# A change to a kernel

A Trainium2 kernel in Tile for eight cores. Each change is traced through the code before it is run; then its result is given, and at the end why.

## The inputs

From the reference program:

~~~python
kernel_name = 'mk_recurrent_d1_jaxref_r4_b4a310'
~~~

The reference program's inputs, by name, type and shape, before any split over the cores:

~~~text
L0_attn_x: bfloat16 [8, 512, 512]
L0_attn_Wq: bfloat16 [512, 512]
L0_attn_Wk: bfloat16 [512, 512]
L0_attn_Wv: bfloat16 [512, 512]
L0_attn_Wo: bfloat16 [512, 512]
L0_ffn_w_fc: bfloat16 [2048, 512]
L0_ffn_w_proj: bfloat16 [512, 2048]
~~~

## The kernel

This version passes the check below.

~~~python
import math
import ml_dtypes
import numpy as np
from concourse import bass, mybir
from concourse.libnrt import PhysicalAddress, get_dma_mask_from_physical, logical_to_physical_core_id
BF = mybir.dt.bfloat16
F32 = mybir.dt.float32
ALU = mybir.AluOpType
ACTF = mybir.ActivationFunctionType
AX = mybir.AxisListType
CORES = ("core_a", "core_b", "hbm")
def input_shard_spec():
    return {
        "L0_attn_x": (CORES, None, None),
        "L0_attn_Wk": (("core_a", "core_b"), "hbm"),
        "L0_attn_Wv": (CORES, None),
        "L0_attn_Wo": (CORES, None),
        "L0_ffn_w_fc": (CORES, None),
        "L0_ffn_w_proj": (None, CORES),
    }
def _consts():
    p = np.arange(128)
    t = np.arange(512)
    j = (p % 32) // 2
    inv = np.exp(-math.log(10000.0) * (2.0 * j) / 32.0)
    ang = t[None, :] * inv[:, None]
    sign = np.where(p % 2 == 0, -1.0, 1.0)[:, None]
    table = np.concatenate([np.cos(ang), np.sin(ang) * sign], axis=1)
    return np.eye(128).astype(ml_dtypes.bfloat16), table.astype(ml_dtypes.bfloat16)
def kernel(tc, ins, outs):
    nc = tc.nc
    out = outs[0]
    S = 512
    ET = mybir.EngineType
    x_d = ins["L0_attn_x"][:, :, :].rearrange("b (t p) d -> p (b t) d", p=128)
    wq_d = ins["L0_attn_Wq"][:, :].rearrange("(o p) i -> p o i", p=128)
    fc_d = ins["L0_ffn_w_fc"][:, :].rearrange("(o p) i -> p o i", p=128)
    pj_d = ins["L0_ffn_w_proj"][:, :].rearrange("(o p) f -> p o f", p=128)
    id_np, table_np = _consts()
    id_d = nc.inline_tensor(id_np, name="identity")
    cst_d = nc.inline_tensor(table_np, name="rope_table")
    with (
        tc.sbuf_pool(name="big", bufs=1) as big,
        tc.sbuf_pool(name="work", bufs=2) as work,
        tc.sbuf_pool(name="pp", bufs=4) as pp,
        tc.tile_pool(name="rows", bufs=1, space=bass.MemoryType.DRAM) as rows,
        tc.psum_pool(name="ps_s", bufs=2) as ps_s,
        tc.psum_pool(name="ps_mm", bufs=1) as ps_mm,
        tc.psum_pool(name="ps_av", bufs=2) as ps_av,
    ):
        ident = big.tile([128, 128], BF, name="ident")
        x_sb = big.tile([128, 4, S], BF, name="x_sb")
        wq_sb = big.tile([128, 4, 512], BF, name="wq_sb")
        wk_sb = big.tile([128, 256], BF, name="wk_sb")
        allK = big.tile([128, 8, 2, 128], BF, name="allK")
        vo_sb = big.tile([128, 512], BF, name="vo_sb")
        allVO = big.tile([128, 8, 4, 128], BF, name="allVO")
        fc_sb = big.tile([128, 2, 512], BF, name="fc_sb")
        pj_sb = big.tile([128, 4, 256], BF, name="pj_sb")
        cst = big.tile([128, 1024], BF, name="cst")
        cos = cst[:, 0:512]
        sin = cst[:, 512:1024]
        safe = big.tile([128, 8, 64], BF, name="safe")
        part_all = big.tile([128, 8, 2], F32, name="part_all")
        allF = big.tile([128, 8, 1024], BF, name="allF")
        allP = big.tile([128, 8, 1028], BF, name="allP")
        ev = [big.tile([128, 8, 512], BF, name="ev%d" % i) for i in range(2)]
        evn = [big.tile([128, 4, 512], BF, name="evn%d" % i) for i in range(2)]
        evh = [big.tile([128, 4, 256], BF, name="evh%d" % i) for i in range(4)]
        nc.scalar.preload_act_table_set("gelu_and_others")
        pid = nc.sync.partition_id()
        for tt in range(4):
            nc.sync.dma_start(out=x_sb[:, tt, :], in_=x_d[:, tt, :])
        nc.sync.dma_start(out=ident[:], in_=id_d[:, :])
        nc.sync.dma_start(out=wq_sb[:, 0:2], in_=wq_d[:, 0:2])
        nc.sync.dma_start(out=wq_sb[:, 2:4], in_=wq_d[:, 2:4])
        nc.sync.dma_start(out=wk_sb[:], in_=ins["L0_attn_Wk"][:, :])
        nc.sync.dma_start(out=fc_sb[:], in_=fc_d)
        nc.sync.dma_start(out=pj_sb[:], in_=pj_d)
        nc.sync.dma_start(out=vo_sb[0:64, :], in_=ins["L0_attn_Wv"][:, :])
        nc.sync.dma_start(out=vo_sb[64:128, :], in_=ins["L0_attn_Wo"][:, :])
        nc.sync.dma_start(out=cst[:], in_=cst_d[:, :])
        for e in evh:
            nc.vector.memset(e[:].rearrange("p r f -> p (r f)").bitcast(F32), 0.0)
        zero = big.tile([128, 128], BF, name="zero")
        nc.gpsimd.memset(zero[:], 0.0)
        mhalf = big.tile([128, 4], F32, name="mhalf")
        nc.gpsimd.memset(mhalf[:], -0.5)
        ones_f = big.tile([128, 128], F32, name="ones_f")
        nc.gpsimd.memset(ones_f[:], 1.0)
        ones_b = big.tile([128, 128], BF, name="ones_b")
        nc.gpsimd.memset(ones_b[:], 1.0)
        v_sb = big.tile([128, 4, 16, 33], BF, name="v_sb")
        nc.gpsimd.memset(v_sb[:, :, :, 32:33], 1.0)
        for e in evn:
            nc.gpsimd.memset(e[:].rearrange("p r f -> p (r f)").bitcast(F32), 0.0)
        with (
            tc.collective(
                replica_groups=[list(range(8))],
                shared_outs=[part_all[:], safe[:], allK[:], allVO[:], allF[:], allP[:]] + [e[:] for e in ev + evn + evh],
                sems=14,
            ) as cc,
            tc.manual_schedule(engines={ET.PE, ET.Activation, ET.DVE, ET.Pool}),
        ):
            sems = cc.sems
            def gather(k, dst, src):
                inc = cc.remote_dma_broadcast_einops(dst, src, remote_sem=sems[k], repeat="R p f -> S p R f")
                cc.wait_inc(sems[k], inc, acquire=[dst])
            stats = big.tile([128, 4, 6], F32, name="stats")
            mv = big.tile([128, 4, 2], F32, name="mv")
            ve2 = big.tile([128, 4], F32, name="ve2")
            rstd2 = big.tile([128, 4], F32, name="rstd2")
            ve1 = big.tile([128, 4], F32, name="ve1")
            rstd1 = big.tile([128, 4], F32, name="rstd1")
            cfac = big.tile([128, 4], F32, name="cfac")
            xf = big.tile([128, 4, S], BF, name="xf")
            xfT = big.tile([128, 4, S], BF, name="xfT")
            wTq = big.tile([128, 4, 512], BF, name="wTq")
            def ln_stats(tt):
                nc.vector.bn_stats(stats[:, tt, :], x_sb[:, tt, :])
            def ln_moments(tt):
                nc.vector.bn_aggr(mv[:, tt, :], stats[:, tt, :])
            def ln_scale(a, b):
                nc.vector.tensor_scalar(ve2[:, a:b], mv[:, a:b, 1], 1.0 + 1e-6, 1e-11, ALU.mult, ALU.add)
                nc.gpsimd.tensor_tensor(rstd2[:, a:b], ve2[:, a:b], mhalf[:, a:b], ALU.pow)
            def ln_apply(tt):
                nc.vector.tensor_scalar(xf[:, tt, :], x_sb[:, tt, :], mv[:, tt, 0:1], rstd2[:, tt : tt + 1], ALU.subtract, ALU.mult)
            def xf_transpose(tt, pt):
                for ic in range(4):
                    nc.tensor.transpose(pt[:, ic, :], xf[:, tt, ic * 128 : (ic + 1) * 128], ident[:])
            def w_transpose(src, half):
                pt = ps_mm.tile([128, 4, 256], BF, name="m%d" % half)
                for o in range(2):
                    for ic in range(4):
                        nc.tensor.transpose(pt[:, ic, o * 128 : (o + 1) * 128], src[:, half * 2 + o, ic * 128 : (ic + 1) * 128], ident[:])
                return pt
            def tok(tt):
                return slice(tt * 128, (tt + 1) * 128)
            def row_broadcast(name, col):
                line = rows.tile([4, 128], F32, name=name + "_line")
                row = big.tile([128, 512], F32, name=name)
                nc.sync.dma_start(out=line[:, :].rearrange("k p -> p k"), in_=col[:])
                nc.sync.dma_start(out=row[:], in_=line[:, :].rearrange("k p -> (k p)").partition_broadcast(128))
                return row
            warm = ps_s.tile([128, 2, 512], F32, name="s")
            for _ in range(38):
                nc.tensor.matmul(warm[:, 0, 0:128], zero[:], zero[:], start=True, stop=True)
            ln_stats(0)
            ln_stats(1)
            ln_moments(0)
            ln_moments(1)
            ln_scale(0, 2)
            r = 512.0**-0.5
            dev = [work.tile([128, S], BF, name="dev%d" % k, bufs=1) for k in range(2)]
            m2 = big.tile([128, 1], F32, name="m2")
            nc.scalar.activation(dev[0][:], x_sb[:, 2, :], ACTF.Copy, scale=-r / 512.0, accum_out=m2[:])
            nc.scalar.activation(dev[1][:], x_sb[:, 2, :], ACTF.Square, scale=r, bias=m2[:], accum_out=mv[:, 2, 1:2])
            ln_stats(3)
            ln_moments(3)
            nc.vector.tensor_scalar(mv[:, 2, 0:1], m2[:], -1.0 / r, None, ALU.mult)
            ln_scale(2, 4)
            ln_apply(0)
            ln_apply(1)
            ln_apply(2)
            ln_apply(3)
            nc.gpsimd.tensor_scalar(ve1[:], mv[:, :, 1], 1e-5, None, ALU.add)
            nc.gpsimd.tensor_tensor(rstd1[:], ve1[:], mhalf[:], ALU.pow)
            nc.gpsimd.tensor_tensor(cfac[:], ve2[:], rstd2[:], ALU.mult)
            nc.gpsimd.tensor_tensor(cfac[:], cfac[:], rstd1[:], ALU.mult)
            cb = row_broadcast("cb", cfac)
            def rope_cos(raw):
                qc = work.tile([128, 2, 512], BF, name="qc")
                for k in range(2):
                    nc.gpsimd.tensor_tensor(qc[:, k, :], raw[:, k, :], cosc[:], ALU.mult)
                return qc
            swap = [i ^ 1 for i in range(32)]
            def rope_sin(w, c0, raw, qc):
                sh = pp.tile([128, 2, 512], BF, name="pe")
                nc.vector.stream_shuffle(sh[:].rearrange("p a b -> p (a b)").bitcast(F32), raw[:].rearrange("p a b -> p (a b)").bitcast(F32), swap)
                qs = pp.tile([128, 2, 512], BF, name="pe")
                for k in range(2):
                    nc.vector.tensor_tensor(qs[:, k, :], sh[:, k, :], sinc[:], ALU.mult)
                nc.vector.tensor_tensor(qkT[:, w, c0 : c0 + 2, :], qc[:], qs[:], ALU.add)
            tot = big.tile([128, 2], F32, name="tot")
            gam = big.tile([128, 2], F32, name="gam")
            thr = big.tile([128, 2], F32, name="thr")
            nthr = big.tile([128, 2], F32, name="nthr")
            mineF = big.tile([128, 1024], BF, name="mineF")
            mineP = big.tile([128, 1028], BF, name="mineP")
            def thresholds():
                nc.vector.tensor_reduce(tot[:], part_all[:].rearrange("p r f -> p f r"), AX.X, ALU.add)
                nc.vector.tensor_scalar(nthr[:], tot[:], -0.5 / 1048576.0, -0.5e-6, ALU.mult, ALU.add)
                nc.vector.tensor_scalar(thr[:], tot[:], 0.5 / 1048576.0, 0.5e-6, ALU.mult, ALU.add)
                nc.vector.tensor_scalar(gam[:], tot[:], 1.0 / 1048576.0, None, ALU.mult)
            def ternary(t, k):
                neg = work.tile([128, 1024], BF, name="scr")
                pos = work.tile([128, 1024], BF, name="scr")
                nc.vector.tensor_scalar(neg[:], fpT[:, k, :], nthr[:, k : k + 1], None, ALU.is_lt)
                nc.vector.tensor_scalar(pos[:], fpT[:, k, :], thr[:, k : k + 1], None, ALU.is_gt)
                nc.vector.tensor_tensor(t, pos[:], neg[:], ALU.subtract)
            def values_of(tt):
                ps = ps_mm.tile([128, 512], F32, name="m%d" % (tt % 2))
                for ic in range(4):
                    nc.tensor.matmul(ps[:], xfT[:, ic, tok(tt)], allVO[:, :, ic, 0:64], start=ic == 0, stop=ic == 3)
                nc.scalar.activation(v_sb[:, tt, :, 0:32], ps[:].rearrange("p (h d) -> p h d", h=16), ACTF.Copy, scale=cfac[:, tt : tt + 1])
            def qk(w, c0, banks=None):
                ps = [b[:] for b in banks] if banks else ps_s.tile([128, 2, 512], F32, name="s")
                for k in range(2):
                    c = c0 + k
                    for ic in range(4):
                        wT = wTq[:, ic, c * 128 : (c + 1) * 128] if w == 0 else allK[:, 2 * c + ic // 2, ic % 2, :]
                        nc.tensor.matmul(ps[k] if banks else ps[:, k, :], wT, xfT[:, ic, :], start=ic == 0, stop=ic == 3)
                    yield
                raw = work.tile([128, 2, 512], BF, name="raw", bufs=3)
                if banks:
                    for k in range(2):
                        nc.scalar.copy(raw[:, k, :], ps[k])
                else:
                    nc.scalar.copy(raw[:], ps[:])
                yield raw
            def run(gen):
                for raw in gen:
                    pass
                return raw
            qkT = big.tile([128, 2, 4, S], BF, name="qkT")
            part = big.tile([128, 2], F32, name="part")
            mineK = big.tile([128, 256], BF, name="mineK")
            mineVO = big.tile([128, 512], BF, name="mineVO")
            partm = big.tile([128, 2], F32, name="partm")
            fpT = big.tile([128, 2, 1024], BF, name="fpT")
            cosc = big.tile([128, 512], BF, name="cosc")
            sinc = big.tile([128, 512], BF, name="sinc")
            wqa = w_transpose(wq_sb, 0)
            nc.scalar.copy(wTq[:, :, 0:128], wqa[:, :, 0:128])
            wqb = w_transpose(wq_sb, 1)
            xp = [ps_av.tile([128, 4, 128], BF, name="av") for _ in range(2)]
            for tt in range(2):
                xf_transpose(tt, xp[tt])
                nc.scalar.copy(xfT[:, :, tok(tt)], xp[tt][:])
            xp.append(ps_s.tile([128, 4, 128], BF, name="s"))
            xf_transpose(2, xp[2])
            nc.vector.tensor_copy(xfT[:, :, tok(2)], xp[2][:])
            rawT = ps_s.tile([128, 2, 1024], BF, name="s")
            def fc_transpose(fo):
                for ic in range(4):
                    nc.tensor.transpose(rawT[:, 0, ic * 256 + fo * 128 : ic * 256 + fo * 128 + 128], fc_sb[:, fo, ic * 128 : (ic + 1) * 128], ident[:])
            fc_transpose(0)
            xp.append(ps_av.tile([128, 4, 128], BF, name="av"))
            xf_transpose(3, xp[3])
            nc.vector.tensor_copy(xfT[:, :, tok(3)], xp[3][:])
            fc_transpose(1)
            for fo in range(2):
                for oc in range(4):
                    nc.tensor.transpose(rawT[:, 1, fo * 512 + oc * 128 : fo * 512 + (oc + 1) * 128], pj_sb[:, oc, fo * 128 : (fo + 1) * 128], ident[:])
            kp = ps_av.tile([128, 2, 128], BF, name="av")
            for ic in range(2):
                nc.tensor.transpose(kp[:, ic, :], wk_sb[:, ic * 128 : (ic + 1) * 128], ident[:])
            nc.scalar.copy(mineK[:], kp[:].rearrange("p a b -> p (a b)"))
            gather(8, allK[:].rearrange("p r a b -> p r (a b)"), mineK[:])
            vop = ps_av.tile([128, 4, 128], BF, name="av")
            for ic in range(4):
                nc.tensor.transpose(vop[:, ic, :], vo_sb[:, ic * 128 : (ic + 1) * 128], ident[:])
            nc.scalar.copy(mineVO[:], vop[:].rearrange("p a b -> p (a b)"))
            nc.vector.tensor_copy(wTq[:, :, 128:256], wqa[:, :, 128:256])
            nc.vector.tensor_reduce(part[:, 0:1], fc_sb[:].rearrange("p a b -> p (a b)"), AX.X, ALU.add, apply_absolute_value=True)
            scr = work.tile([128, 1024], BF, name="scr")
            nc.scalar.activation(scr[:], pj_sb[:].rearrange("p a b -> p (a b)"), ACTF.Abs, accum_out=part[:, 1:2])
            for h in range(2):
                nc.vector.tensor_copy(wTq[:, :, 256 + h * 128 : 384 + h * 128], wqb[:, :, h * 128 : h * 128 + 128])
            q0 = qk(0, 0)
            next(q0)
            next(q0)
            gp = ps_av.tile([128, 512], F32, name="av")
            nc.tensor.matmul(gp[:, 0:2], ones_f[:], part[:], start=True, stop=True)
            nc.vector.tensor_copy(partm[:], gp[:, 0:2])
            gather(0, part_all[:], partm[:])
            nc.vector.tensor_copy(fpT[:, 0, :], rawT[:, 0, :])
            gather(7, allVO[:].rearrange("p r a b -> p r (a b)"), mineVO[:])
            raw_q0 = run(q0)
            nc.vector.tensor_copy(fpT[:, 1, :], rawT[:, 1, :])
            raw_q1 = run(qk(0, 2, [ps_mm.tile([128, 512], F32, name="m%d" % k) for k in range(2)]))
            thresholds()
            ternary(mineF[:], 0)
            nc.vector.tensor_tensor(cosc[:], cb[:], cos, ALU.mult)
            nc.vector.tensor_tensor(sinc[:], cb[:], sin, ALU.mult)
            gather(1, allF[:], mineF[:])
            qc_q0 = rope_cos(raw_q0)
            raw_k0 = run(qk(1, 0))
            rope_sin(0, 0, raw_q0, qc_q0)
            qc_q1 = rope_cos(raw_q1)
            rope_sin(0, 2, raw_q1, qc_q1)
            raw_k1 = run(qk(1, 2))
            qc_k0 = rope_cos(raw_k0)
            for tt in range(4):
                values_of(tt)
            qc_k1 = rope_cos(raw_k1)
            rope_sin(1, 0, raw_k0, qc_k0)
            rope_sin(1, 2, raw_k1, qc_k1)
            ternary(mineP[:, 0:1024], 1)
            hT = big.tile([128, 16, S], BF, name="hT")
            sums = {}
            def up(r):
                ps = ps_s.tile([128, 2, 512], F32, name="s")
                for fo in range(2):
                    for ic in range(4):
                        o = ic * 256 + fo * 128
                        nc.tensor.matmul(ps[:, fo, :], allF[:, r, o : o + 128], xfT[:, ic, :], start=ic == 0, stop=ic == 3)
                h = hT[:, 2 * r : 2 * r + 2, :]
                nc.scalar.activation(h, ps[:], ACTF.Gelu, scale=gam[:, 0:1])
                sums[r] = [None, None]
                if r < 7:
                    hidden_sum(r)
                    hidden_square(r)
                    hidden_square_sum(r)
                if 1 <= r < 6:
                    for a, b in zip(sums[r - 1], sums[r]):
                        nc.vector.tensor_tensor(b[:], a[:], b[:], ALU.add)
            def hidden_sum(r):
                h1 = work.tile([128, S], BF, name="h1", bufs=3)
                nc.gpsimd.tensor_tensor(h1[:], hT[:, 2 * r, :], hT[:, 2 * r + 1, :], ALU.add)
                sums[r][0] = h1
            def hidden_square(r):
                sq = work.tile([128, 2, S], BF, name="sq")
                h = hT[:, 2 * r : 2 * r + 2, :]
                nc.vector.tensor_tensor(sq[:], h, h, ALU.mult)
                sums[r][1] = sq
            def hidden_square_sum(r):
                sq = sums[r][1]
                h2 = work.tile([128, S], BF, name="h2", bufs=3)
                nc.vector.tensor_tensor(h2[:], sq[:, 0, :], sq[:, 1, :], ALU.add)
                sums[r][1] = h2
            def hidden_stats(r, ks):
                for k in ks:
                    for tt in range(4):
                        nc.tensor.matmul(st_ps[:, k, tt : tt + 1], sums[r][k][:, tok(tt)], ones_b[:, 0:1], start=False, stop=r == 7, skip_group_check=True)
            for r in range(8):
                up(r)
                if r == 2:
                    rc = ps_mm.tile([128, 4], F32, name="m0")
                    for oc in range(4):
                        for fo in range(2):
                            o = fo * 512 + oc * 128
                            nc.tensor.matmul(rc[:, oc : oc + 1], mineP[:, o : o + 128], ones_b[:, 0:1], start=fo == 0, stop=fo == 1)
                    nc.vector.tensor_copy(mineP[:, 1024:1028], rc[:])
                    gather(2, allP[:], mineP[:])
                    st_ps = ps_av.tile([128, 2, 4], F32, name="av")
                    nc.tensor.matmul(st_ps[:].rearrange("p a b -> p (a b)"), zero[:], zero[:, 0:8], start=True, stop=False, skip_group_check=True)
                if r == 7:
                    hidden_stats(5, (0, 1))
                if r == 5:
                    rcs = big.tile([128, 4], F32, name="rcs")
                    nc.vector.tensor_reduce(rcs[:], allP[:, :, 1024:1028].rearrange("p r f -> p f r"), AX.X, ALU.add)
                    rs = row_broadcast("rs", rcs)
            inv_sqrt = 1.0 / math.sqrt(32.0)
            order = [0, 2, 3, 1]
            groups = {0: [4], 1: [2, 2], 2: [1, 1, 1, 1], 3: [1, 1, 1, 1]}
            units = [(qt, sum(groups[qt][:k]), nh) for qt in order for k, nh in enumerate(groups[qt])]
            rec_all = big.tile([128, 64], F32, name="rec_all")
            first = [sum(nh * 4 for _, _, nh in units[:u]) for u in range(len(units))]
            recs = [rec_all[:, k : k + nh * 4].rearrange("p (a b c) -> p a b c", b=4, c=1) for k, (_, _, nh) in zip(first, units)]
            pes = {}
            gates = {}
            ctxs = {}
            ctxTs = {}
            pos = {}
            nm = big.tile([128, 4], F32, name="nm")
            hs = big.tile([128, 4], F32, name="hs")
            ps_of = {}
            down_ps = {}
            def scores(u):
                qt, c0, nh = units[u]
                n = qt + 1
                ps = [ps_s.tile([128, 2, 512], F32, name="s") for _ in range(2)]
                for ci in range(nh):
                    for kc in range(n):
                        for j in range(4):
                            o = (ci * n + kc) * 128
                            nc.tensor.matmul(
                                ps[j // 2][:, j % 2, o : o + 128],
                                qkT[j * 32 : j * 32 + 32, 1, c0 + ci, tok(kc)],
                                qkT[j * 32 : j * 32 + 32, 0, c0 + ci, tok(qt)],
                                start=True,
                                stop=True,
                            )
                ps_of[u] = ps
            def exps(u, half):
                qt, c0, nh = units[u]
                n = qt + 1
                pe = pp.tile([128, 2, nh, n, 128], BF, name="pe")
                nc.scalar.activation(
                    pe[:].rearrange("p b c k q -> p b (c k q)"), ps_of[u][half][:, :, 0 : nh * n * 128], ACTF.Exp, scale=inv_sqrt
                )
                pes[u, half] = pe
            def causal(u, half):
                qt, c0, nh = units[u]
                pe = pes[u, half]
                nc.gpsimd.affine_select(
                    pe[:, :, :, qt, :], pe[:, :, :, qt, :],
                    pattern=[[0, 2], [0, nh], [1, 128]], compare_op=ALU.is_ge, fill=0.0, base=0, channel_multiplier=-1,
                )
            def values(u, part, half):
                qt, c0, nh = units[u]
                n = qt + 1
                nc2 = min(nh, 2)
                if half == 0:
                    ctxs[u, part] = ps_av.tile([128, nc2, 4, 33], F32, name="av")
                av = ctxs[u, part]
                pe = pes[u, half]
                for j in (2 * half, 2 * half + 1):
                    for ci in range(nc2):
                        h = (c0 + part * 2 + ci) * 4 + j
                        for kc in range(n):
                            nc.tensor.matmul(av[:, ci, j, :], pe[:, j % 2, part * 2 + ci, kc, :], v_sb[:, kc, h, :], start=kc == 0, stop=kc == n - 1)
            def normalise(u, part):
                nc2 = min(units[u][2], 2)
                av = ctxs[u, part]
                ctx = work.tile([128, nc2, 4, 32], BF, name="ctx", bufs=4)
                rec = recs[u][:, part * 2 : part * 2 + nc2]
                nc.vector.reciprocal(rec, av[:, :, :, 32:33])
                nc.vector.tensor_tensor(ctx[:], av[:, :, :, 0:32], rec.to_broadcast([128, nc2, 4, 32]), ALU.mult)
                ctxs[u, part] = ctx
            def flip(u, part):
                nc2 = min(units[u][2], 2)
                ctx = ctxs.pop((u, part))
                ct = ps_av.tile([128, nc2, 128], BF, name="av")
                for ci in range(nc2):
                    nc.tensor.transpose(ct[:, ci, :], ctx[:, ci].rearrange("p a b -> p (a b)"), ident[:])
                ctxTs[u, part] = ct
            def keep(u, part, engine="V"):
                ct = ctxTs[u, part]
                ctxT = work.tile([128, min(units[u][2], 2), 128], BF, name="ctxT", bufs=4)
                if engine == "A":
                    nc.scalar.copy(ctxT[:], ct[:])
                else:
                    nc.vector.tensor_copy(ctxT[:], ct[:])
                ctxTs[u, part] = ctxT
            def wo(u, part, ci):
                qt, c0, nh = units[u]
                ctxT = ctxTs[u, part]
                c = c0 + part * 2 + ci
                if c == 0:
                    pos[qt] = ps_mm.tile([128, 512], F32, name="m1")
                po = pos[qt]
                nc.tensor.matmul(po[:], ctxT[:, ci, :], allVO[:, :, c, 64:128], start=c == 0, stop=c == 3, skip_group_check=True)
            po_half = {}
            down_half = {}
            def half_bank(table, h, bank):
                if h not in table:
                    table[h] = ps_s.tile([128, 2, 512], F32, name="s")[:, 0, 0:256] if h else ps_mm.tile([128, 512], F32, name=bank)[:, 0:256]
                return table[h]
            def wo_last(u, part, ci, h):
                c = units[u][1] + part * 2 + ci
                po = half_bank(po_half, h, "m1")
                nc.tensor.matmul(po, ctxTs[u, part][:, ci, :], allVO[:, h * 4 : h * 4 + 4, c, 64:128], start=c == 0, stop=c == 3)
            def down_last(i, h):
                c = i - 48
                o = (c % 2) * 512 + h * 256
                ps = half_bank(down_half, h, "m0")
                nc.tensor.matmul(ps, hT[:, c, tok(order[3])], allP[:, c // 2, o : o + 256], start=c == 0, stop=c == 15)
            def down(i):
                k, c = divmod(i, 16)
                qt = order[k]
                if c == 0:
                    down_ps[k] = ps_mm.tile([128, 512], F32, name="m0")
                nc.tensor.matmul(down_ps[k][:], hT[:, c, tok(qt)], allP[:, c // 2, (c % 2) * 512 : (c % 2) * 512 + 512], start=c == 0, stop=c == 15)
            us, ths, hus = {}, {}, {}
            whole = slice(0, 512)
            def column_half(k):
                return slice(k * 256, k * 256 + 256)
            def once(table, k, dtype, name, bufs=4):
                if k not in table:
                    table[k] = work.tile([128, 512], dtype, name=name, bufs=bufs)
                return table[k]
            def drain(k, cols=whole):
                us[k] = u = allF[:, k, :].bitcast(F32)
                qt = order[k]
                ps = down_half[cols.start // 256] if k == 3 else down_ps[k][:, cols]
                nc.vector.scalar_tensor_tensor(u[:, cols], rs[:, cols], nm[:, qt : qt + 1], ps, ALU.mult, ALU.add)
            def squash(k, cols=whole):
                ths[k] = th = allF[:, 4 + k, :].bitcast(F32)
                nc.scalar.activation(th[:, cols], us[k][:, cols], ACTF.Tanh, scale=hs[:, order[k] : order[k] + 1])
            def halve(k, engine="V", cols=whole):
                hu = once(hus, k, BF, "hu", 2)
                if engine == "A":
                    nc.scalar.activation(hu[:, cols], us[k][:, cols], ACTF.Copy, scale=hs[:, order[k] : order[k] + 1])
                    return
                nc.vector.tensor_scalar(hu[:, cols], us[k][:, cols], hs[:, order[k] : order[k] + 1], None, ALU.mult)
            def gate(k, cols=whole):
                part = k + cols.start // 256
                if part in late:
                    sgs[part] = work.tile([128, cols.stop - cols.start], BF, name="sg%d" % (k == 3))
                    nc.vector.scalar_tensor_tensor(sgs[part][:], ths[k][:, cols], 1.0, pus[part][:], ALU.add, ALU.mult)
                    return
                g = once(gates, order[k], BF, "g", 4)
                nc.vector.scalar_tensor_tensor(g[:, cols], ths[k][:, cols], 1.0, hus[k][:, cols], ALU.add, ALU.mult)
            late = {4}
            sgs, pus = {}, {}
            def gated(k, cols=whole):
                qt = order[k]
                part = k + cols.start // 256
                po = po_half[part - 3] if k == 3 else pos[qt][:]
                name = "%s%d" % ("pu" if part in late else "sg", k == 3)
                t = work.tile([128, cols.stop - cols.start], BF, name=name)
                if part in late:
                    pus[part] = t
                    nc.vector.scalar_tensor_tensor(t[:], po, hs[:, qt : qt + 1], us[k][:, cols], ALU.mult, ALU.mult)
                else:
                    sgs[part] = t
                    nc.vector.tensor_tensor(t[:], po, gates[qt][:, cols], ALU.mult)
            def residual(k, engine="V"):
                qt = order[k]
                sg = sgs[k]
                y = evn[0][:, 0, :] if k == 2 else work.tile([128, 512], BF, name="y")[:]
                (nc.gpsimd if engine == "P" else nc.vector).tensor_tensor(y, sg[:], x_sb[:, qt, :], ALU.add)
                sgs[k] = y
            def publish(k):
                qt = order[k]
                if k == 2:
                    send([[(evn[0], sems[5]), (evn[1], sems[6])]])
                    with tc.If(pid == 0):
                        for h in range(2):
                            nc.sync.dma_start(out=out[4 * h : 4 * h + 4, tok(qt), :].rearrange("r p d -> p r d"), in_=evn[h][:])
                    return
                gather(3 + k, ev[k][:], sgs[k])
                with tc.If(pid == 0):
                    nc.sync.dma_start(out=out[:, tok(qt), :].rearrange("r p d -> p r d"), in_=ev[k][:])
            yh = {}
            def finish_half(k):
                nc.vector.tensor_tensor(evh[2 * k][:, 0, :], sgs[3 + k][:], x_sb[:, order[3], column_half(k)], ALU.add)
            def send(pieces, between=None):
                for arm in tc.SwitchCoreId([ET.Pool], n=512):
                    node, base = arm.pa.node_id, arm.logical - arm.logical % 8
                    cores = [logical_to_physical_core_id(base + r, node, trn_type="TRN2") for r in range(8)]
                    masks = [get_dma_mask_from_physical(c, cores[0]) for c in cores]
                    to, me = PhysicalAddress.from_phys(cores[0]), arm.logical % 8
                    for k, targets in enumerate(pieces):
                        dst, sem = targets[me // 4]
                        if me:
                            src = targets[0][0][:, 0, :]
                            cc.remote_dma(dst[:, me % 4, :], src, remote_sem=sem, pid=to.pnc, routing_id=to.rid, dma_engine_mask=masks[me])
                        if k == 0 and between:
                            between()
                    if me == 0:
                        for targets in pieces:
                            for (dst, sem), senders in zip(targets, (masks[1:4], masks[4:8])):
                                cc.wait_inc(sem, sum(bin(m).count("1") for m in senders), acquire=[dst[:]])
            good = big.tile([128, 1], mybir.dt.int32, name="good")
            same = big.tile([128, 64], BF, name="same")
            def check_sums():
                inside = big.tile([128, 64], BF, name="inside")
                nc.gpsimd.tensor_scalar(inside[:], rec_all[:], 1e-25, None, ALU.is_ge)
                nc.gpsimd.tensor_scalar(same[:], rec_all[:], 1e25, None, ALU.is_le)
                nc.gpsimd.tensor_tensor(same[:], inside[:], same[:], ALU.mult)
            def share_check():
                inc = cc.remote_dma_broadcast_einops(safe[:], same[:], remote_sem=sems[13], repeat="R p f -> S p R f")
                cc.wait_inc(sems[13], inc, acquire=[safe[:]])
            def total_good():
                cp = ps_s.tile([128, 2, 512], F32, name="s")
                nc.tensor.matmul(cp[:, 0, :], ones_b[:], safe[:].rearrange("p r f -> p (r f)"), start=True, stop=True)
                total = big.tile([128, 1], F32, name="total")
                junk = work.tile([128, 512], BF, name="y")
                nc.scalar.activation(junk[:], cp[:, 0, :], ACTF.Copy, accum_out=total[:])
                nc.scalar.copy(good[:], total[:])
            def send_last():
                send([[(evh[2 * k + h], sems[9 + 2 * k + h]) for h in range(2)] for k in range(2)], share_check)
                with tc.If(pid == 0):
                    for k in range(2):
                        for h in range(2):
                            nc.sync.dma_start(out=out[4 * h : 4 * h + 4, tok(order[3]), k * 256 : k * 256 + 256].rearrange("r p d -> p r d"), in_=evh[2 * k + h][:])
            def norm_mean():
                nc.vector.tensor_scalar(nm[:], st_ps[:, 0, :], -1.0 / 2048.0, None, ALU.mult)
            hv = big.tile([128, 4], F32, name="hv")
            def norm_scale():
                hq = big.tile([128, 4], F32, name="hq")
                nc.vector.tensor_scalar(hv[:], st_ps[:, 1, :], 1.0 / 2048.0, None, ALU.mult)
                nc.vector.tensor_tensor(hq[:], nm[:], nm[:], ALU.mult)
                nc.vector.tensor_tensor(hv[:], hv[:], hq[:], ALU.subtract)
                nc.vector.tensor_scalar(hv[:], hv[:], 0.0, 1e-6, ALU.max, ALU.add)
            def norm_pow():
                nc.gpsimd.tensor_tensor(hs[:], hv[:], mhalf[:], ALU.pow)
            def norm_gain():
                nc.vector.tensor_scalar(hs[:], hs[:], gam[:, 1:2], 0.5, ALU.mult, ALU.mult)
            plan = """
            D0 HC GEL D1 D2 ST6 D3 TBL D4 HA SQ S0 D5 HB D6 EB0 D7 ST7b ST7a D8 NS D9 EA0 D10 MB0 D11 D12 D13 S1 MA0 D14 EA1 D15 U0
            HSP EB1 VA0.0 VA0.1 VB0.0 VB0.1 X0.0 D16 MB1 S2 HS MA1 D17 X0.1 EA2 F0.0 D18 C0.0 D19 H0 EB2 F0.1 VA1.0 MA2 VB1.0 C0.1
            D20 T0 X1.0 VA2.0 MB2 S3 D21 EA3 G0 F1.0 D22 VB2.0 D23 C1.0 EB3 X2.0 D24 MA3 D25 D26 MB3 S4 F2.0 VA3.0 EA4 VB3.0 C2.0
            W0.0.0 X3.0 W0.0.1 EB4 W0.1.0 MA4 W0.1.1 F3.0 D27 SG0 MB4 S5 D28 C3.0 EA5 Y0@P VA4.0 VB4.0 W1.0.0 X4.0 W2.0.0 EB5 W3.0.0
            P0 D29 MA5 F4.0 D30 D31 C4.0@A MB5 S6 U1 VA5.0 EA6 VB5.0 W4.0.0 H1 D32 X5.0 D33 EB6 D34 MA6 D35 D36 T1 D37 MB6 S7 D38 G1
            EA7 VA6.0 VB6.0 D39 SG1 D40 EB7 D41 MA7 X6.0 D42 D43 Y1 D44 MB7 S8 P1 D45 EA8 F6.0 F5.0 D46 C6.0 D47 VA7.0 EB8 U2 VB7.0
            MA8 X7.0 D48a C5.0@A D49a T2 MB8 H2 S9 W5.0.0 EB9 W6.0.0 G2 VA8.0 VB8.0 F7.0 D50a EA9 X8.0 D51a MB9 D52a D53a C7.0 D54a
            D55a F8.0 W7.0.0 C8.0@A MA9 S10 W8.0.0 EA10 D56a VA9.0 SG2 D57a D58a D59a D60a EB10 D61a Y2 MA10 D48b D49b D50b D51b P2
            D62a VB9.0 MB10 VA10.0 X9.0 D63a D52b D53b D54b U3a VB10.0 F9.0 D55b X10.0 D56b C9.0@A D57b D58b T3a D59b H3a D60b KA
            F10.0 D61b G3a D62b C10.0@A W9.0.0a D63b W9.0.1a W10.0.0a U3b W10.0.1a W9.0.0b W9.0.1b SG3a W10.0.0b T3b W10.0.1b Y3a
            SG3b G3b Y3b
            """.split()
            def do(token):
                token, _, engine = token.partition("@")
                extra = [engine] if engine else []
                if token in fixed:
                    fixed[token](*extra)
                    return
                if token[0] in "DW" and token[-1] in "ab":
                    args = [int(a) for a in token[1:-1].split(".")]
                    (down_last if token[0] == "D" else wo_last)(*args, "ab".index(token[-1]))
                    return
                name = token.rstrip("0123456789.")
                args = [int(a) for a in token[len(name) :].split(".")]
                steps[name](*args, *extra)
            fixed = {
                "GEL": lambda: None,
                "HC": lambda: None,
                "U3a": lambda: drain(3, column_half(0)),
                "U3b": lambda: drain(3, column_half(1)),
                "T3a": lambda: squash(3, column_half(0)),
                "T3b": lambda: squash(3, column_half(1)),
                "H3a": lambda e="V": halve(3, e, column_half(0)),
                "H3b": lambda e="V": halve(3, e, column_half(1)),
                "G3a": lambda: gate(3, column_half(0)),
                "G3b": lambda: gate(3, column_half(1)),
                "SG3a": lambda: gated(3, column_half(0)),
                "SG3b": lambda: gated(3, column_half(1)),
                "Y3a": lambda: finish_half(0),
                "Y3b": lambda: finish_half(1),
                "TBL": lambda: nc.scalar.preload_act_table_set("exp_and_others"),
                "HA": lambda: hidden_sum(7),
                "SQ": lambda: hidden_square(7),
                "HB": lambda: hidden_square_sum(7),
                "ST6": lambda: hidden_stats(6, (0, 1)),
                "ST7a": lambda: hidden_stats(7, (0,)),
                "ST7b": lambda: hidden_stats(7, (1,)),
                "NS": lambda: (norm_mean(), norm_scale()),
                "HSP": norm_pow,
                "HS": norm_gain,
                "KA": check_sums,
            }
            steps = {
                "S": scores,
                "EA": lambda u: exps(u, 0),
                "EB": lambda u: exps(u, 1),
                "MA": lambda u: causal(u, 0),
                "MB": lambda u: causal(u, 1),
                "VA": lambda u, p: values(u, p, 0),
                "VB": lambda u, p: values(u, p, 1),
                "X": normalise,
                "F": flip,
                "C": keep,
                "W": wo,
                "D": down,
                "U": drain,
                "T": squash,
                "H": halve,
                "G": gate,
                "SG": gated,
                "Y": residual,
                "P": publish,
            }
            for token in plan:
                do(token)
            send_last()
            total_good()
            n_good = nc.values_load(good[0:1, 0:1], min_val=0, max_val=65536, skip_runtime_bounds_check_because="a count of 65536 comparisons")
        with tc.If(n_good < 65536):
            ys = [hT[:, qt, :] for qt in range(4)]
            acc = hT[:, 4:12, :].rearrange("p a b -> p (a b)").bitcast(F32).rearrange("p (a b) -> p a b", a=4)
            mask = hT[:, 12:16, :]
            nc.vector.memset(acc[:], 0.0)
            nc.gpsimd.memset(mask[:], 0.0)
            for qt in range(4):
                nc.gpsimd.affine_select(
                    mask[:, qt, :], mask[:, qt, :],
                    pattern=[[-1, 512]], compare_op=ALU.is_ge, fill=-3e38, base=128 * qt, channel_multiplier=1,
                )
            def slow_heads(c, qt):
                q = allP[:, 4, 0:128]
                k = allP[:, 5, 0:512]
                qs, ks = (qkT[:, w, :, :].rearrange("p c s -> p (c s)") for w in range(2))
                nc.scalar.copy(q, qs[:, bass.ds(c * 512 + qt * 128, 128)])
                nc.scalar.copy(k, ks[:, bass.ds(c * 512, 512)])
                ctx = work.tile([128, 1, 4, 32], BF, name="ctx", bufs=4)
                for j in range(4):
                    rows = slice(j * 32, j * 32 + 32)
                    ps = ps_s.tile([128, 2, 512], F32, name="s")
                    nc.tensor.matmul(ps[:, 0, :], q[rows, :], k[rows, :], start=True, stop=True)
                    sc = allP[:, j, 0:1024].bitcast(F32)
                    nc.vector.tensor_tensor(sc, ps[:, 0, :], mask[:, bass.ds(qt, 1), :].rearrange("p a b -> p (a b)"), ALU.add)
                    top = work.tile([128, 2], F32, name="top")
                    nc.vector.tensor_reduce(top[:, 0:1], sc, AX.X, ALU.max)
                    nc.vector.tensor_scalar(top[:, 1:2], top[:, 0:1], -inv_sqrt, None, ALU.mult)
                    pe = pp.tile([128, 4, 128], BF, name="pe")
                    nc.scalar.activation(pe[:].rearrange("p a b -> p (a b)"), sc, ACTF.Exp, scale=inv_sqrt, bias=top[:, 1:2])
                    tp = ps_av.tile([128, 4, 128], BF, name="av")
                    for kc in range(4):
                        nc.tensor.transpose(tp[:, kc, :], pe[:, kc, :], ident[:])
                    pT = pp.tile([128, 4, 128], BF, name="pe")
                    nc.vector.tensor_copy(pT[:], tp[:])
                    av = ps_av.tile([128, 33], F32, name="av")
                    for kc in range(4):
                        nc.tensor.matmul(av[:], pT[:, kc, :], v_sb[:, kc, bass.ds(c * 4 + j, 1), :].rearrange("p a b -> p (a b)"), start=kc == 0, stop=kc == 3)
                    inv = work.tile([128, 1], F32, name="inv")
                    nc.vector.reciprocal(inv[:], av[:, 32:33])
                    nc.vector.tensor_scalar(ctx[:, 0, j, :], av[:, 0:32], inv[:, 0:1], None, ALU.mult)
                ct = ps_av.tile([128, 128], BF, name="av")
                nc.tensor.transpose(ct[:], ctx[:, 0].rearrange("p a b -> p (a b)"), ident[:])
                ctxT = work.tile([128, 1, 128], BF, name="ctxT", bufs=4)
                nc.vector.tensor_copy(ctxT[:, 0, :], ct[:])
                po = ps_mm.tile([128, 512], F32, name="m1")
                nc.tensor.matmul(po[:], ctxT[:, 0, :], allVO[:, :, bass.ds(c, 1), 64:128].rearrange("p r a b -> p r (a b)"), start=True, stop=True)
                a = acc[:, bass.ds(qt, 1), :].rearrange("p a b -> p (a b)")
                nc.vector.tensor_tensor(a, a, po[:], ALU.add)
            with tc.For_i(0, 4, 1) as c:
                with tc.For_i(0, 4, 1) as qt:
                    slow_heads(c, qt)
            for k, qt in enumerate(order):
                sc = allP[:, k, 0:1024].bitcast(F32)
                nc.vector.scalar_tensor_tensor(sc, acc[:, qt, :], hs[:, qt : qt + 1], us[k], ALU.mult, ALU.mult)
                sg = work.tile([128, 512], BF, name="sg0")
                nc.vector.scalar_tensor_tensor(sg[:], ths[k], 1.0, sc, ALU.add, ALU.mult)
                nc.vector.tensor_tensor(ys[qt], sg[:], x_sb[:, qt, :], ALU.add)
            all_ys = [e[:] for e in ev] + [allP[:, :, k * 512 : k * 512 + 512] for k in range(2)]
            with tc.collective(replica_groups=[list(range(8))], shared_outs=all_ys, sems=4) as cc:
                for qt in range(4):
                    inc = cc.remote_dma_broadcast_einops(all_ys[qt], ys[qt], remote_sem=cc.sems[qt], repeat="R p f -> S p R f")
                    cc.wait_inc(cc.sems[qt], inc, acquire=[all_ys[qt]])
                    nc.sync.dma_start(out=out[:, tok(qt), :].rearrange("r p d -> p r d"), in_=all_ys[qt])
~~~

## The check

Each version is built for the chip and then run in the instruction-level simulator with its race detector on. The run must end, and the outputs must be finite and agree with the reference within bounds. A version can fail by a data race, a semaphore race, a deadlock, NaN or inf, wrong values, a read of memory that it has not written, or a refusal by the build. The simulator fills memory that was never written with NaN and refuses most reads of bytes that still belong to an earlier tile. Tile gives a tile its slot at its first write; tiles of one tag take their slots in the order in which the code first writes them, while other ready work may be reordered; a deadlock over slots is found when the kernel is built.

## Change 1, to the kernel above

~~~diff
--- before.py
+++ after.py
@@ -66,7 +66,7 @@
         allP = big.tile([128, 8, 1028], BF, name="allP")
         ev = [big.tile([128, 8, 512], BF, name="ev%d" % i) for i in range(2)]
         evn = [big.tile([128, 4, 512], BF, name="evn%d" % i) for i in range(2)]
-        evh = [big.tile([128, 4, 256], BF, name="evh%d" % i) for i in range(4)]
+        evh = [big.tile([128, n, 256], BF, name="evh%d" % i) for i, n in enumerate((4, 4, 4, 4))]
         nc.scalar.preload_act_table_set("gelu_and_others")
         pid = nc.sync.partition_id()
         for tt in range(4):
@@ -493,7 +493,7 @@
                     return
                 g = once(gates, order[k], BF, "g", 4)
                 nc.vector.scalar_tensor_tensor(g[:, cols], ths[k][:, cols], 1.0, hus[k][:, cols], ALU.add, ALU.mult)
-            late = {4}
+            late = set()
             sgs, pus = {}, {}
             def gated(k, cols=whole):
                 qt = order[k]
@@ -581,17 +581,17 @@
             def norm_gain():
                 nc.vector.tensor_scalar(hs[:], hs[:], gam[:, 1:2], 0.5, ALU.mult, ALU.mult)
             plan = """
-            D0 HC GEL D1 D2 ST6 D3 TBL D4 HA SQ S0 D5 HB D6 EB0 D7 ST7b ST7a D8 NS D9 EA0 D10 MB0 D11 D12 D13 S1 MA0 D14 EA1 D15 U0
-            HSP EB1 VA0.0 VA0.1 VB0.0 VB0.1 X0.0 D16 MB1 S2 HS MA1 D17 X0.1 EA2 F0.0 D18 C0.0 D19 H0 EB2 F0.1 VA1.0 MA2 VB1.0 C0.1
-            D20 T0 X1.0 VA2.0 MB2 S3 D21 EA3 G0 F1.0 D22 VB2.0 D23 C1.0 EB3 X2.0 D24 MA3 D25 D26 MB3 S4 F2.0 VA3.0 EA4 VB3.0 C2.0
-            W0.0.0 X3.0 W0.0.1 EB4 W0.1.0 MA4 W0.1.1 F3.0 D27 SG0 MB4 S5 D28 C3.0 EA5 Y0@P VA4.0 VB4.0 W1.0.0 X4.0 W2.0.0 EB5 W3.0.0
-            P0 D29 MA5 F4.0 D30 D31 C4.0@A MB5 S6 U1 VA5.0 EA6 VB5.0 W4.0.0 H1 D32 X5.0 D33 EB6 D34 MA6 D35 D36 T1 D37 MB6 S7 D38 G1
-            EA7 VA6.0 VB6.0 D39 SG1 D40 EB7 D41 MA7 X6.0 D42 D43 Y1 D44 MB7 S8 P1 D45 EA8 F6.0 F5.0 D46 C6.0 D47 VA7.0 EB8 U2 VB7.0
-            MA8 X7.0 D48a C5.0@A D49a T2 MB8 H2 S9 W5.0.0 EB9 W6.0.0 G2 VA8.0 VB8.0 F7.0 D50a EA9 X8.0 D51a MB9 D52a D53a C7.0 D54a
-            D55a F8.0 W7.0.0 C8.0@A MA9 S10 W8.0.0 EA10 D56a VA9.0 SG2 D57a D58a D59a D60a EB10 D61a Y2 MA10 D48b D49b D50b D51b P2
-            D62a VB9.0 MB10 VA10.0 X9.0 D63a D52b D53b D54b U3a VB10.0 F9.0 D55b X10.0 D56b C9.0@A D57b D58b T3a D59b H3a D60b KA
-            F10.0 D61b G3a D62b C10.0@A W9.0.0a D63b W9.0.1a W10.0.0a U3b W10.0.1a W9.0.0b W9.0.1b SG3a W10.0.0b T3b W10.0.1b Y3a
-            SG3b G3b Y3b
+            D0 HC GEL D1 D2 ST6 D3 TBL D4 HA SQ S0 D5 HB D6 EB0 D7 D8 D9 D10 EA0 ST7b MB0 D11 D12 ST7a D13 NS S1 MA0 D14 EA1 D15 U0
+            HSP EB1 VA0.0 VA0.1 VB0.0 VB0.1 X0.0 D16 MA1 S2 HS MB1 D17 X0.1 EA2 F0.0 D18 C0.0 D19 H0 EB2 F0.1 D20 MA2 C0.1 VA1.0
+            VB1.0 T0 VA2.0 MB2 S3 X1.0 D21 EA3 G0 D22 F1.0 D23 VB2.0 EB3 W0.0.0 MA3 X2.0 W0.0.1 W0.1.0 C1.0@A MB3 S4 VA3.0 F2.0 EB4
+            VB3.0 W0.1.1 X3.0 D24 EA4 D25 SG0 MB4 D26 F3.0 D27 C2.0@A C3.0 MA4 S5 Y0@P D28 EA5 VA4.0 VB4.0 W1.0.0 X4.0 W2.0.0 P0 EB5
+            W3.0.0 MA5 D29 F4.0 D30 C4.0 D31 MB5 S6 U1 VA5.0 EA6 VB5.0 W4.0.0 H1 D32 X5.0 D33 EB6 D34 MA6 D35 D36 T1 D37 MB6 S7 D38
+            G1 EA7 D39 D40 D41 SG1 D42 EB7 MA7 VA6.0 D43 Y1 VB6.0 D44 P1 X6.0 S8 MB7 D45 EB8 F6.0 F5.0 D46 C6.0 C5.0 D47 VA7.0 EA8
+            U2 W5.0.0 MB8 W6.0.0 VB7.0 H2 D48a T2 D49a MA8 S9 X7.0 D50a G2 D51a EB9 F7.0 VA8.0 VB8.0 C7.0 D52a D53a X8.0 W7.0.0 EA9
+            MB9 D54a D55a F8.0 D56a D57a C8.0 D58a D59a MA9 S10 W8.0.0 EA10 D60a VA9.0 SG2 D61a D62a D63a VB9.0 EB10 Y2 D48b MA10
+            D49b U3a D50b D51b D52b P2 X9.0 D53b H3a@A D54b MB10 D55b D56b T3a VA10.0 F9.0 D57b G3a VB10.0 C9.0@A D58b D59b X10.0
+            D60b D61b W9.0.0b W9.0.0a D62b KA F10.0 D63b W9.0.1a C10.0 W9.0.1b U3b W10.0.0a W10.0.1a W10.0.0b H3b@A W10.0.1b SG3a
+            T3b Y3a G3b SG3b Y3b
             """.split()
             def do(token):
                 token, _, engine = token.partition("@")
@@ -716,9 +716,12 @@
                 sg = work.tile([128, 512], BF, name="sg0")
                 nc.vector.scalar_tensor_tensor(sg[:], ths[k], 1.0, sc, ALU.add, ALU.mult)
                 nc.vector.tensor_tensor(ys[qt], sg[:], x_sb[:, qt, :], ALU.add)
-            all_ys = [e[:] for e in ev] + [allP[:, :, k * 512 : k * 512 + 512] for k in range(2)]
-            with tc.collective(replica_groups=[list(range(8))], shared_outs=all_ys, sems=4) as cc:
-                for qt in range(4):
-                    inc = cc.remote_dma_broadcast_einops(all_ys[qt], ys[qt], remote_sem=cc.sems[qt], repeat="R p f -> S p R f")
-                    cc.wait_inc(cc.sems[qt], inc, acquire=[all_ys[qt]])
-                    nc.sync.dma_start(out=out[:, tok(qt), :].rearrange("r p d -> p r d"), in_=all_ys[qt])
+            all_ys = [t[:, :, 0:1024] for t in (allF, allP)]
+            with tc.collective(replica_groups=[list(range(8))], shared_outs=all_ys, sems=2) as cc:
+                for k in range(2):
+                    pair = hT[:, 2 * k : 2 * k + 2, :].rearrange("p a b -> p (a b)")
+                    inc = cc.remote_dma_broadcast_einops(all_ys[k], pair, remote_sem=cc.sems[k], repeat="R p f -> S p R f")
+                    cc.wait_inc(cc.sems[k], inc, acquire=[all_ys[k]])
+            for qt in range(4):
+                part_ys = all_ys[qt // 2][:, :, qt % 2 * 512 : qt % 2 * 512 + 512]
+                nc.gpsimd.dma_start(out=out[:, tok(qt), :].rearrange("r p d -> p r d"), in_=part_ys)
~~~

### Trace

1. Hunks in order.
 - `evh` shapes come from `(4, 4, 4, 4)`: four tiles of [128, 4, 256], as before.
 - `late = set()`: alters tags `sg1` and `pu1`, plus `gate` and `gated` for part 4.
 - `plan` is reordered: every PSUM tag (`s`, `m0`, `m1`, `av`) and the SBUF tags `pe`, `ctx`, `ctxT`, `hu`, `g` are affected. `H3b@A` and `H3a@A` are new on ScalarE, and some `C` tokens move between VectorE and ScalarE.
 - Recovery branch: two gathers into `allF` and `allP[:, :, 0:1024]` with 2 semaphores replace four. Output DMAs move to `nc.gpsimd`, after the collective.

2. `evh`: `n` takes 4 four times and the names stay `evh0` to `evh3`. The memset, `send_last` and `shared_outs` see the same shapes. Nothing changes.

3. `late`. For k=3, cols 256:512, part = 3+1 = 4. `gate` no longer returns early and reads `hus[3][:, cols]`. Who writes that half? Previously no token did; now `H3b@A` calls `halve(3, "A", column_half(1))`, after `U3b` and before `G3b`. `G3b` also needs `T3b`, and the tail reads `U3b ... H3b@A W10.0.1b SG3a T3b Y3a G3b SG3b Y3b`. Both precede it. `gated` then takes the else branch and multiplies `po_half[1]` by `gates[1][:, 256:512]`, just written. `finish_half(1)` reads `sgs[4]`, set in that branch. One PSUM input and one SBUF input on VectorE is legal. `sg1` has two slots for two tiles, and `pu1` disappears, so SBUF use falls.

4. Is the ScalarE form of `halve` legal? `nc.scalar.activation(hu[:, cols], ..., ACTF.Copy, scale=hs[...])` takes a [128,1] scale; the Trainium skill's ScalarE page allows scale as a per-partition pointer, and `values_of` uses the same form. `fixed["H3a"]` accepts `e`, so `do` passes "A" correctly.

5. Does the plan still issue every step? D0–D15, D16–D31 and D32–D47 each appear once, ascending. D48a–D63a and D48b–D63b are complete. c=0 starts and c=15 stops in each. `U0` follows D15, `U1` follows D31, `U2` follows D47, `U3a` follows D63a, `U3b` follows D63b.

6. Bank `m0`, one slot: D16 needs U0, D32 needs U1, D48a needs U2. Each U is earlier in the text. Bank `m1`: W0.0.0, W0.0.1, W0.1.0, W0.1.1, then SG0, before W1.0.0; W4.0.0 then SG1, before W5.0.0; W8.0.0 then SG2, before W9.0.0a. All hold, so neither single slot waits on a later reader.

7. Tag `s`, two slots, two tiles per `S`. S1 follows EB0 and EA0; S2 follows EA1, EB1; S3 follows EA2, EB2; S4 follows EA3, EB3; S5 follows EB4, EA4; S6, S7, S8 follow their pairs; S9 follows EB8, EA8; S10 follows EB9, EA9. `down_half[1]` is first written at D48b, after EA10 and EB10. `po_half[1]` is first written at W9.0.0b, now ahead of W9.0.0a: the second slot, also freed by then. `cp` in `total_good` comes after U3b and SG3b. No shortage.

8. Tag `av`, two slots, `st_ps` holding one. NS reads `st_ps`; it now stands after D13, and ST7b, ST7a stand before it. VA0.0 and VA0.1 follow NS, so both slots are available. Then:
 - X0.0 and X0.1 free both; F0.0/C0.0 and F0.1/C0.1 close before VA1.0.
 - VA1, VA2 live (2); X1 frees one, F1 takes it (2); X2 and C1 free both before VA3.
 - VA3, F2 (2); X3 frees one, F3 takes it; C2, C3 free both before VA4.
 - VA5, X5, then VA6, X6; F6, F5 (2); C6, C5 before VA7.
 - F7, VA8 (2); C7, X8; F8, C8; VA9, X9; VA10, F9 (2); C9, X10; F10.
 Never a third.

9. Tag `pe`, four slots. The tightest point is EB7: `EA7 D39 ... EB7 MA7 VA6.0` leaves EA6, EB6, EA7 live, so EB7 is the fourth. EB8 comes after VA6.0 and VB6.0. EA3 follows VA1, VB1 and VA2; EA10 finds only EB9 and EA9 live. It fits.

10. Is any probability read before its mask? M precedes V per half: MA2 before VA2, then MB2 before VB2; MB8 and MA8 before VA8; MA10 and MB10 before VA10. Unit 7: MA7 and MB7 both before VA7. VA always precedes VB, so `ctxs` exists.

11. Chains X→F→C→W. F5 follows X5 and C5 precedes W5.0.0; C9.0@A precedes W9.0.0b; C10.0 precedes W10.0.0a. Contexts are [c0..c3] in order per half: W9.0.0, W9.0.1, W10.0.0, W10.0.1 for both a and b, start at c=0 and stop at c=3. `ctxT` peaks at C0.1, C1, then C1, C2, C3: below four. `KA` follows X10.0, so all of `rec_all` is written.

12. Statistics: HB precedes ST7b and HA precedes ST7a. NS precedes U0 (`nm`); HSP, HS precede H0 and T0 (`hs`). The wider distance of NS only delays them.

13. `hu`, two slots: H2 comes after G0, H3a after G1. `sg0`: SG2 after Y0. `g` has four tiles in four slots. Could a Pool order cycle form? P1 now precedes MB7, P2 still precedes MB10. Every core sends its broadcast before waiting, and in P2 the sending cores do not wait for core 0, so the wait's increment never depends on a later instruction of the same queue.

14. Recovery branch. Could a peer write `allF` while `us[k]` or `ths[k]` is still being read here? The list `all_ys` is in `shared_outs`, and the former version put `allP`, equally used as scratch `sc`, under the same entry. The entry's handshake is not printed, so no fault can be rested on it. Shapes: `pair` is [128, 1024], destinations [128, 8, 1024]; `qt // 2` and `qt % 2 * 512` recover rows 0,1 and 2,3. Each semaphore serves one gather. `ev` tiles in BF were stored by `nc.sync` into `out`, so the gpsimd DMA needs no cast. The branch executes only if `n_good < 65536`, which ordinary scores do not reach.

15. Weighing: no ordering fault, missing token or slot cycle appears. The riskiest new read is `hus[3][:, 256:512]` in `G3b`, closed by `H3b@A` ahead of it. The residual doubt is the unseen collective entry over `allF`. The forecast is a pass.

Verdict before the run: it passes the check (chance of passing: 88 in 100).

### Result

The version passed the check.

## Why change 1 passed

A near version deadlocked:

~~~text
concourse.bass_interp.DeadlockException: Deadlock detected!
Tile ctxT_957 (needed by I-958, InstTensorCopy from kernel.py::435) is waiting for a slot of tag 'ctxT' (without tag= or offset=, a tile's tag is its name) of pool 'work' (bufs=4); all of that tag's slots are held by ctxT_805, ctxT_846, ctxT_889, ctxT_901.
Tile av_1012 (needed by I-1013, InstMatmult from kernel.py::413) is waiting for a slot of tag 'av' (without tag= or offset=, a tile's tag is its name) of pool 'ps_av' (bufs=2); all of that tag's slots are held by av_941, av_995.
If the tiles on a line above must be live at the same time, raise bufs= for their tag or give some of them another tag.
[cut]
~~~

From that version to this one (the hunks that bear on the fault; 3 others are left out):

~~~diff
--- before.py
+++ after.py
@@ -582,15 +582,15 @@
                 nc.vector.tensor_scalar(hs[:], hs[:], gam[:, 1:2], 0.5, ALU.mult, ALU.mult)
             plan = """
-            D0 HC GEL D1 D2 ST6 D3 TBL D4 SQ HA S0 D5 HB D6 EB0 D7 ST7a ST7b D8 NS D9 EA0 D10 MB0 D11 D12 D13 S1 MA0 D14 EA1 D15 U0
-            HSP EB1 VA0.0 VB0.0 VA0.1 VB0.1 X0.0 D16 MA1 S2 X0.1 MB1 D17 EA2 VA1.0 HS D18 H0 VB1.0 F0.0 EB2 D19 X1.0 MA2 D20 C0.0
-            D21 T0 MB2 S3 VA2.0 F0.1 EA3 G0 VB2.0 D22 D23 C0.1 EB3 D24 X2.0 MA3 D25 D26 MB3 S4 F1.0 VA3.0 EA4 VB3.0 C1.0 D27 X3.0
-            F2.0 D28 EB4 D29 C2.0 MA4 D30 D31 MB4 S5 U1 VA4.0 VB4.0 EA5 F3.0 W0.0.0 X4.0 D32 D33 H1 EB5 D34 MA5 C3.0 D35 D36 D37 T1
-            MB5 S6 D38 G1 EA6 D39 D40 D41 D42 EB6 MA6 D43 VA5.0 VB5.0 VA6.0 MB6 X5.0 S7 D44 EB7 VB6.0 W0.0.1 X6.0 W0.1.0 W0.1.1 EA7
-            F4.0 MB7 D45 SG0 D46 F5.0 D47 C4.0 S8 MA7 Y0 C5.0 W1.0.0 U2 P0 EA8 VA7.0 VB7.0 F6.0 W2.0.0 H2 W3.0.0 EB8 C6.0 MA8 W4.0.0
-            X7.0 D48a D49a SG1 D50a VA8.0 T2 F7.0 MB8 S9 C7.0 Y1 W5.0.0 EB9 G2 VB8.0 P1 W6.0.0 W7.0.0 X8.0 D51a EA9 D52a MB9 D53a
-            F8.0 D54a D55a C8.0 D56a D57a W8.0.0 MA9 S10 SG2 D58a D59a EA10 VA9.0 Y2 VB9.0 D60a D61a X9.0 D62a P2 EB10 D63a D48b
-            MA10 D49b U3a D50b F9.0 D51b D52b H3a T3a VA10.0 MB10 C9.0 D53b D54b G3a W9.0.0a W9.0.1a W9.0.0b VB10.0 W9.0.1b D55b
-            X10.0 D56b D57b D58b D59b D60b KA F10.0 D61b D62b C10.0 D63b W10.0.0a U3b W10.0.1a W10.0.0b W10.0.1b SG3a T3b SG3b Y3a
-            G3b Y3b
+            D0 HC GEL D1 D2 ST6 D3 TBL D4 HA SQ S0 D5 HB D6 EB0 D7 D8 D9 D10 EA0 ST7b MB0 D11 D12 ST7a D13 NS S1 MA0 D14 EA1 D15 U0
+            HSP EB1 VA0.0 VA0.1 VB0.0 VB0.1 X0.0 D16 MA1 S2 HS MB1 D17 X0.1 EA2 F0.0 D18 C0.0 D19 H0 EB2 F0.1 D20 MA2 C0.1 VA1.0
+            VB1.0 T0 VA2.0 MB2 S3 X1.0 D21 EA3 G0 D22 F1.0 D23 VB2.0 EB3 W0.0.0 MA3 X2.0 W0.0.1 W0.1.0 C1.0@A MB3 S4 VA3.0 F2.0 EB4
+            VB3.0 W0.1.1 X3.0 D24 EA4 D25 SG0 MB4 D26 F3.0 D27 C2.0@A C3.0 MA4 S5 Y0@P D28 EA5 VA4.0 VB4.0 W1.0.0 X4.0 W2.0.0 P0 EB5
+            W3.0.0 MA5 D29 F4.0 D30 C4.0 D31 MB5 S6 U1 VA5.0 EA6 VB5.0 W4.0.0 H1 D32 X5.0 D33 EB6 D34 MA6 D35 D36 T1 D37 MB6 S7 D38
+            G1 EA7 D39 D40 D41 SG1 D42 EB7 MA7 VA6.0 D43 Y1 VB6.0 D44 P1 X6.0 S8 MB7 D45 EB8 F6.0 F5.0 D46 C6.0 C5.0 D47 VA7.0 EA8
+            U2 W5.0.0 MB8 W6.0.0 VB7.0 H2 D48a T2 D49a MA8 S9 X7.0 D50a G2 D51a EB9 F7.0 VA8.0 VB8.0 C7.0 D52a D53a X8.0 W7.0.0 EA9
+            MB9 D54a D55a F8.0 D56a D57a C8.0 D58a D59a MA9 S10 W8.0.0 EA10 D60a VA9.0 SG2 D61a D62a D63a VB9.0 EB10 Y2 D48b MA10
+            D49b U3a D50b D51b D52b P2 X9.0 D53b H3a@A D54b MB10 D55b D56b T3a VA10.0 F9.0 D57b G3a VB10.0 C9.0@A D58b D59b X10.0
+            D60b D61b W9.0.0b W9.0.0a D62b KA F10.0 D63b W9.0.1a C10.0 W9.0.1b U3b W10.0.0a W10.0.1a W10.0.0b H3b@A W10.0.1b SG3a
+            T3b Y3a G3b SG3b Y3b
             """.split()
             def do(token):
~~~

The riskiest place is the reordered `plan`: tags `av` (2 slots) and `ctxT` (4 slots) are reused in a fixed order, and PE, VectorE, ScalarE and Pool follow the written order under `tc.manual_schedule`.

The near version shows the break. By the order of the plan, `C0.0`, `C0.1`, `C1.0` and `C2.0` hold the four `ctxT` slots. `C3.0` needs a fifth, freed by `W0.0.1`, the last reader of `C0.0`'s tile. The near plan writes `C3.0` before `VA5.0 VB5.0 VA6.0 ... VB6.0 W0.0.1`. `F3.0`'s tile (av_941) waits for `C3.0`. `VA5.0`'s tile (av_995; the sixteen matmuls of `VA5.0` and `VB5.0` lie between it and av_1012) waits for `X5.0`, which is behind `C3.0` on VectorE. So `VA6.0` (I-1013) finds no `av` slot and holds PE ahead of `W0.0.1`: a cycle. The build found it, so there is no program to run.

Here `W0.0.0 MA3 X2.0 W0.0.1 W0.1.0 C1.0@A` and then `W0.1.1` come before `C2.0@A C3.0`. At most three `ctxT` tiles are live, and `C2.0`, `C3.0` free both `av` slots before `VA4.0`. The rule, that a slot's last reader must not queue behind an instruction that needs the waiting write, comes from the message and the code.

On a chip. No chip run of this version is shown, and a pass in the simulator leaves that open.

The trace in hindsight. The forecast was right. Steps 8 and 11 decided it: recounted, `av` never exceeds two and `ctxT` peaks at three ("below four" holds). Step 9's count of four at EB7 is right; EB1 (EB0, EA0, EA1, EB1) and EB2 (EA1, EB1, EA2, EB2) reach four too, and still fit.

Step 13 is false in "sends its broadcast before waiting": `cc.wait_inc` by default executes nothing and holds no engine; later accesses to the `acquire` buffers wait, and Pool is not held at `cc.wait_inc` itself. Its conclusion stands.

Step 14 rested on the unprinted collective entry and guessed that scores stay in range. The pass settles the build's slot order. It leaves open the recovery gathers into `allF`, since whether that branch executed is not shown (likely not run).

To carry over. When a plan of instructions is reordered under a manual schedule, check for each tile that needs a full tag's slot that the last reader freeing it is not queued, on its own engine, behind something that waits for that tile's first write or for an instruction queued behind that write. Follow two tags together, since here `ctxT` and `av` closed the cycle jointly.
